# A change to a kernel

A Trainium2 kernel in Tile. Each change is traced through the code before it is run; then its result is given, and at the end why.

## The inputs

From the reference program:

~~~python
kernel_name = 'mk_recurrent_d2_jaxref_r8_4f5700'
~~~

The reference program's inputs, by name, type and shape:

~~~text
L0_attn_x: float32 [16, 256, 128]
L0_attn_Wq: float32 [128, 512]
L0_attn_Wk: float32 [128, 512]
L0_attn_Wv: float32 [128, 128]
L0_attn_Wg: float32 [128, 128]
L0_attn_Wgk1: float32 [128, 16]
L0_attn_Wgk2: float32 [16, 512]
L0_attn_bgk2: float32 [512]
L0_attn_Wo: float32 [128, 128]
L0_attn_gnw: float32 [32]
L0_ffn_Wg: float32 [8, 128]
L0_ffn_W1: float32 [8, 512, 128]
L0_ffn_b1: float32 [8, 512]
L0_ffn_Wo: float32 [128, 256]
L0_ffn_bo: float32 [128]
L1_attn_w_qkv: float32 [128, 384]
L1_attn_w_proj: float32 [128, 128]
L1_ffn_router_w: float32 [16, 128]
L1_ffn_router_bias: float32 [16]
L1_ffn_bank_mag: float32 [16, 128, 256]
L1_ffn_bank_freq: float32 [16, 128, 256]
L1_ffn_bank_phase: float32 [16, 256]
L1_ffn_bank_down: float32 [16, 256, 128]
L1_ffn_norm_w: float32 [128]
~~~

## The kernel

This version passes the check below. Parts that the changes do not touch are left out, as marked.

~~~python
import itertools
import math
from contextlib import ExitStack
import concourse.bass as bass
# ... lines 5 to 11 stand in the diff
AF = mybir.ActivationFunctionType
ALU = mybir.AluOpType
AX = mybir.AxisListType
PSUM = bass.MemoryType.PSUM
P = 128
D = 128
SEQ = 256
CH = 64
BT = 512
NTL = BT // P
NSQ = BT // SEQ
GH, DK, DV = 4, 128, 32
LOW = 16
E0, H0 = 8, 256
AH, AD = 16, 8
E1, H1 = 16, 256
CPB = 8
CP0 = 4
NCH1 = E1 * H1 // P
NT32 = 4096 // P
SLT0 = (2 * 4096 + E0 * (P - 1)) // P
# ... lines 33 to 40 stand in the diff
NEG = -3.0e38
INV2PI = 1.0 / (2.0 * math.pi)
TWOPI = 6.283185
MAGIC = 12582912.0
LN_EXP = "natural_log_exp_and_others"
TRIG = "silu_and_others"
def bc(ap, shape):
    return ap.to_broadcast(shape)
def ib(ap, n):
    s = list(ap.shape)
    return ap.unsqueeze(len(s)).to_broadcast(s + [n])
# ... lines 52 to 59 left out
):
    nc = tc.nc
    NT = x.shape[0]
    NB = NT // BT
    cst = ctx.enter_context(tc.tile_pool(name="cst", bufs=1, side="left"))
    xv = x.rearrange("(b t p) d -> b p t d", p=P, t=NTL)
    ov = out.rearrange("(b t p) d -> b p t d", p=P, t=NTL)
    xs = [cst.tile([P, NTL, D], F32, tag=f"x{b}", name=f"x{b}") for b in range(NB)]
    xnx = [cst.tile([P, NTL, DX], F32, tag=f"xnx{b}", name=f"xnx{b}") for b in range(NB)]
    xns = [t[:, :, 0:D] for t in xnx]
    xnTs = [cst.tile([P, BT], F32, tag=f"xnT{b}", name=f"xnT{b}") for b in range(NB)]
    s_sbs = xns
    nc.sync.dma_start(xs[0], xv[0])
    c0 = ctx.enter_context(ExitStack())
    w0p = c0.enter_context(tc.tile_pool(name="wl0", bufs=1, side="right"))
    sb_wq = w0p.tile([P, GH * DK], F32, name="sb_wq")
    sb_wk = w0p.tile([P, GH * DK], F32, name="sb_wk")
    sb_wvg = w0p.tile([P, 2 * D], F32, name="sb_wvg")
    sb_wgk1 = w0p.tile([P, GH * 32], F32, name="sb_wgk1")
    sb_wgk2 = w0p.tile([P, DK], F32, name="sb_wgk2")
    sb_wo = w0p.tile([P, D], F32, name="sb_wo")
# ... lines 81 to 103 left out
    ident = cst.tile([P, P], F32, name="ident")
    make_identity(nc, ident)
    upper = cst.tile([P, P], F32, name="upper")
    make_upper_triangular(nc, upper, val=1.0, diag=True)
    causal = cst.tile([P, P], F32, name="causal")
    make_causal_mask(nc, causal, mask_val=NEG)
    rev = cst.tile([P, 16], F32, name="rev")
    nc.gpsimd.iota(rev, pattern=[[-1, 16]], base=16, channel_multiplier=0, allow_small_or_imprecise_dtypes=True)
    enum = cst.tile([P, 16], F32, name="enum")
    nc.gpsimd.iota(enum, pattern=[[1, 16]], base=0, channel_multiplier=0, allow_small_or_imprecise_dtypes=True)
    hmask = cst.tile([P, 4], F32, name="hmask")
    nc.vector.tensor_reduce(
        hmask, ident.rearrange("p (r j d) -> p j r d", r=4, j=4), AX.XY, ALU.add
    )
    one16 = cst.tile([P, 1], F32, name="one16")
# ... lines 119 to 124 stand in the diff
    nc.gpsimd.memset(rmask, 1.0)
    nc.gpsimd.memset(rmask[:, 0 : 2 * BT : CH], 0.0)
    blk = w0p.tile([P, P], F32, name="blk")
    nc.gpsimd.memset(blk, 0.0)
    for h in range(GH):
        nc.gpsimd.memset(blk[h * DV : (h + 1) * DV, h * DV : (h + 1) * DV], 1.0 / DV)
    rm32 = cst.tile([P, E1 * NT32], F32, name="rm32")
    nc.gpsimd.memset(rm32, 1.0)
    nc.gpsimd.memset(rm32[:, 0 : E1 * NT32 : NT32], 0.0)
    ups = cst.tile([P, P], F32, name="ups")
    make_upper_triangular(nc, ups, val=1.0, diag=False)
# ... lines 136 to 147 left out
    padrows = [cst.tile([P, slt], F32, name=f"padrow{lay}") for lay, slt in ((0, SLT0), (1, SLT))]
    dram = ctx.enter_context(tc.tile_pool(name="dram", bufs=1, space=bass.MemoryType.DRAM))
    pad = cst.tile([P, DX], F32, name="pad")
    nc.vector.memset(pad, 0.0)
    xsds, yds, fills = [], [], []
    for lay, slt in ((0, SLT0), (1, SLT)):
        xsds.append(dram.tile([slt * P, DX], F32, name=f"xsd{lay}"))
        yds.append(dram.tile([2 * 4096 + slt * P, D], F32, name=f"yd{lay}"))
# ... lines 156 to 158 left out
    SYNC = mybir.DependencyInfo(mybir.DependencyClass.Sync, mybir.DependencyReason.DATA)
    bank = dram.tile([E1, P, WROW], F32, name="bank")
# ... lines 161 to 173 left out
    def rsqrt_(out_, var, mul, eps):
        nc.gpsimd.tensor_scalar(out_, var, mul, eps, ALU.mult, ALU.add)
        nc.gpsimd.tensor_tensor(out_, out_, mhalf[:, : out_.free_size()], ALU.pow)
    def layernorm_T(pool, ps, xb, xnT, xn):
        mv = pool.tile([P, NTL, 2], F32, tag="mv", name="mv")
        for t in range(NTL):
            st = pool.tile([P, 6], F32, tag="st", name="st")
            nc.vector.bn_stats(st, xb[:, t, :])
            nc.vector.bn_aggr(mv[:, t, :], st)
        rs = pool.tile([P, NTL], F32, tag="rs", name="rs")
        rsqrt_(rs, mv[:, :, 1], 1.0, 1e-5)
        pt = ps.tile([P, NTL, P], F32, tag="ps", name="pt")
        for t in range(NTL):
            nc.vector.tensor_scalar(
                xn[:, t, :], xb[:, t, :], mv[:, t, 0:1], rs[:, t : t + 1], ALU.subtract, ALU.mult
            )
            nc.tensor.transpose(pt[:, t, :], xn[:, t, :], ident)
        nc.scalar.copy(xnT, pt.rearrange("p t k -> p (t k)"))
    def top_one(pool, s, ne, oh, m):
        nc.vector.tensor_reduce(m, s, AX.X, ALU.max)
        cand = pool.tile([P, NT32, ne], F32, tag="rt_c", name="rt_c")
        nc.vector.tensor_tensor(cand, s, ib(m, ne), ALU.is_equal)
        nc.vector.tensor_tensor(
            cand, cand, bc(rev[:, 16 - ne : 16].unsqueeze(1), [P, NT32, ne]), ALU.mult
        )
# ... lines 199 to 205 stand in the diff
        tv1 = pool.tile([P, NT32], F32, tag="rt_t1", name="rt_t1")
        tv2 = pool.tile([P, NT32], F32, tag="rt_t2", name="rt_t2")
        ohs = [pool.tile([P, NT32, ne], F32, tag=f"rt_oh{c}", name=f"rt_oh{c}") for c in range(2)]
        if lay == 0:
            nc.vector.tensor_reduce(tv1, sc, AX.X, ALU.max)
            nc.vector.tensor_tensor(sc, sc, ib(tv1, ne), ALU.subtract)
            nc.scalar.activation(sc, sc, AF.Exp)
# ... lines 213 to 220 stand in the diff
            nc.vector.tensor_scalar(w1_, w1_, 1e-9, None, ALU.add)
            nc.vector.reciprocal(w2_, w1_)
            nc.vector.tensor_tensor(w1_, tv1, w2_, ALU.mult)
            nc.vector.tensor_tensor(w2_, tv2, w2_, ALU.mult)
        else:
            nc.vector.tensor_tensor(w2_, tv2, tv1, ALU.subtract)
            nc.scalar.activation(w2_, w2_, AF.Exp)
            nc.vector.tensor_scalar(w1_, w2_, 1.0, None, ALU.add)
            nc.vector.reciprocal(w1_, w1_)
            nc.vector.tensor_tensor(w2_, w2_, w1_, ALU.mult)
        yield
        msk = pool.tile([P, ne, NT32], F32, tag="rt_c", name="msk")
        nc.vector.tensor_tensor(msk.rearrange("p e n -> p n e"), ohs[0], ohs[1], ALU.add)
        cin = pool.tile([P, ne, NT32], F32, tag="rt_cin", name="cin")
        nc.vector.tensor_tensor_scan(
# ... lines 236 to 245 stand in the diff
        inc = pool.tile([P, ne], F32, tag="rt_inc", name="rt_inc")
        nc.vector.tensor_tensor_scan(inc, ones[:, :ne], nt, 0.0, ALU.mult, ALU.add)
        base = pool.tile([P, ne], F32, tag="rt_base", name="rt_base")
# ... lines 249 to 257 stand in the diff
        for c in range(2):
            nc.vector.tensor_tensor(ohs[c], slot.rearrange("p e n -> p n e"), ohs[c], ALU.mult)
            dsf = pool.tile([P, NT32], F32, tag="rt_d", name="rt_d")
            nc.vector.tensor_reduce(dsf, ohs[c], AX.X, ALU.add)
            di = cst.tile([P, NT32], I32, tag=f"rt_di{c}", name=f"rt_di{lay}{c}")
            nc.vector.tensor_copy(di, dsf)
            dst.append(di)
        yield
        ge = pool.tile([P, slt, ne], F32, tag="rt_ge", name="rt_ge")
# ... lines 267 to 281 left out
        yield
        for c in range(2):
            for b in range(NB):
                nc.gpsimd.tensor_copy(xnx[b][:, :, D:DX], ext[:, c, b * NTL : (b + 1) * NTL, :])
                for t in range(NTL):
                    put = nc.gpsimd.indirect_dma_start(
                        out=xsd, out_offset=bass.IndirectOffsetOnAxis(ap=dst[c][:, b * NTL + t : b * NTL + t + 1], axis=0),
                        in_=xnx[b][:, t, :], in_offset=None,
                    )
# ... lines 291 to 297 stand in the diff
        got = nc.sync.dma_start(xg, xsds[lay][j0 * P : (j0 + n) * P, :].rearrange("(j p) d -> p j d", p=P))
        for put in puts[lay]:
            tc.add_manual_dep(got.ins, put.name, SYNC, reason="rows in slots")
        if after is not None:
            tc.add_manual_dep(got.ins, after, SYNC, reason="behind the gated blocks")
# ... lines 303 to 317 stand in the diff
            r0 = c * 4096 + b * BT
            got = nc.sync.dma_start(gg[:, c], yds[lay][r0 : r0 + BT, :].rearrange("(t p) d -> p t d", p=P))
            for give in gives[lay]:
                tc.add_manual_dep(got.ins, give.name, SYNC, reason="results in rows")
        return gg
    def tile_expert(emap, j, ne):
        return nc.values_load(
            emap[0:1, j : j + 1], engines=[mybir.EngineType.SP], min_val=0, max_val=ne - 1,
            skip_runtime_bounds_check_because="clamped to the experts",
        )
    sc1 = cst.tile([P, NT32, E1], F32, name="sc1")
    emap0 = cst.tile([1, SLT0], I32, name="emap0")
    emap1 = cst.tile([1, SLT], I32, name="emap1")
    w1p = ctx.enter_context(tc.tile_pool(name="wl1", bufs=1, side="left"))
    sb_wr = w1p.tile([P, E1], F32, name="sb_wr")
# ... lines 333 to 338 stand in the diff
        hp = cg.enter_context(tc.tile_pool(name="ghp", bufs=2, side="right"))
        rt = cg.enter_context(tc.tile_pool(name="grt", bufs=1, side="right"))
        p2 = cg.enter_context(tc.tile_pool(name="gp2", bufs=2, space=PSUM))
        ps = cg.enter_context(tc.tile_pool(name="gps", bufs=3, space=PSUM))
        pa = cg.enter_context(tc.tile_pool(name="gpa", bufs=1, space=PSUM))
# ... lines 344 to 349 left out
        held, vcopies = {}, []
        sc0 = rt.tile([P, NT32, E0], F32, name="sc0")
        def scores(b, w, out_, ne, bias=None):
            pl = ps.tile([P, NTL, ne], F32, tag="ps", name="plg")
            for t in range(NTL):
                nc.tensor.matmul(pl[:, t, :], xnTs[b][:, t * P : (t + 1) * P], w, start=True, stop=True)
            o = out_[:, b * NTL : (b + 1) * NTL, :]
            if bias is None:
                nc.scalar.copy(o, pl)
            else:
                nc.vector.tensor_tensor(o, pl, bc(bias.unsqueeze(1), [P, NTL, ne]), ALU.add)
        def decays(b):
            xnT, s_sb = xnTs[b], s_sbs[b]
            p_low = ps.tile([P, BT], F32, tag="ps", name="p_low")
# ... lines 364 to 419 left out
            pv = ps.tile([P, NTL, D], F32, tag="ps", name="pv")
# ... lines 421 to 423 left out
            pg = ps.tile([P, BT], F32, tag="ps", name="pg")
# ... lines 425 to 433 left out
        def mixed(b):
            qg, kk, kg, v, sg, s_sb = held.pop(b)
            po = pa.tile([P, BT], F32, tag="po", name="po")
            for s in range(NSQ):
                for t in (2 * s, 2 * s + 1):
                    pA = ps.tile([P, GH, P], F32, tag="ps", name="pA")
# ... lines 440 to 443 left out
                pf = ps.tile([P, GH, P], F32, tag="ps", name="pf0")
# ... lines 445 to 466 left out
            sq = wk_.tile([P, BT], F32, tag="sq", name="sq")
            nc.scalar.activation(sq, po, AF.Square)
            pss = ps.tile([P, BT], F32, tag="ps", name="pss")
# ... lines 470 to 472 left out
            yT = wk_.tile([P, BT], F32, tag="sq", name="yT")
# ... lines 474 to 476 left out
            p_s = ps.tile([P, NTL, D], F32, tag="ps", name="p_s")
# ... lines 478 to 481 left out
        def experts0():
            for j0 in range(0, SLT0, CP0):
                n = min(CP0, SLT0 - j0)
                xg, di = slots_in(hp, "xg0", 0, j0, n, vcopies[min(FIRST + j0 * SPAN // SLT0, len(vcopies) - 1)].name)
                wts, nbs = [], []
                for j in range(j0, j0 + n):
                    reg = tile_expert(emap0, j, E0)
                    wt = hp.tile([P, 2 * H0], F32, tag="wt0", name="wt0", bufs=5)
# ... lines 490 to 494 left out
                pt = ps.tile([P, CP0, P], F32, tag="ps", name="pxt0")
# ... lines 496 to 501 left out
                for i0 in range(0, n, 2):
                    m = min(2, n - i0)
                    pf = p2.tile([P, 2, 4, P], F32, tag="p2", name="pf0")
# ... lines 505 to 525 left out
                    gts.append(gt)
                    yield
                pe = ps.tile([P, CP0, D], F32, tag="ps", name="pe0")
                for i in range(n):
                    for c in range(2):
                        nc.tensor.matmul(
                            pe[:, i, :], gts[i // 2][:, i % 2, c, :], sb_wo0[:, c, :], start=(c == 0), stop=(c == 1)
                        )
# ... lines 534 to 555 stand in the diff
            yield
        def gated():
            for b in range(NB + 1):
                both = [decays(b)] if b < NB else []
                both += [mixed(b - 1)] if b else []
                while both:
                    for g in list(both):
                        if next(g, both) is both:
                            both.remove(g)
                        else:
                            yield
        for _ in norms(0):
# ... lines 568 to 571 left out
        tiles = experts0()
        main = gated()
        for _ in main:
            for _ in range(2):
                if next(first, tiles) is tiles:
                    break
            done = len(vcopies) - 1 - FIRST
            if done >= 0:
                for _ in range(PACE):
                    next(tiles, None)
        for _ in first:
            pass
        for _ in tiles:
# ... lines 585 to 604 stand in the diff
        for name, c0_ in (("q", 0), ("k", D)):
            wa = kp.tile([P, 4, 32], F32, name=f"w{name}a")
            wb = kp.tile([P, 4, 32], F32, name=f"w{name}b")
            for w_, lo, n_, w0 in ((wa, 0, 24, c0_), (wb, 0, 8, c0_ + 12 * AD)):
                nc.vector.memset(w_, 0.0)
                nc.vector.tensor_copy(
                    w_[:, :, lo : lo + n_], sb_wqkv[:, w0 : w0 + 4 * n_].rearrange("p (s r) -> p s r", s=4)
                )
            sb_wqk.append((wa.rearrange("p s r -> p (s r)"), wb.rearrange("p s r -> p (s r)")))
        (wqA, wqB), (wkA, wkB) = sb_wqk
        mrow = kp.tile([P, 4], F32, name="mrow")
        nc.vector.tensor_reduce(
            mrow, ident.rearrange("p (s r) -> p r s", s=4)[:, 24:28, :], AX.X, ALU.add
        )
        qmask = kp.tile([P, 4], F32, name="qmask")
        nc.vector.tensor_tensor(qmask[:, 0:3], hmask[:, 0:3], mrow[:, 0:3], ALU.add)
        nc.vector.tensor_tensor(qmask[:, 3:4], hmask[:, 0:1], mrow[:, 3:4], ALU.add)
        identb = kp.tile([P, P], BF16, name="identb")
        nc.vector.tensor_copy(identb, ident)
# ... lines 624 to 630 stand in the diff
            nc.vector.memset(ng, 0.0)
            negms.append(ng)
        for i in range(2):
            va = kp.tile([P, NTL, 4, 32], F32, name=f"va{i}")
            vb = kp.tile([P, NTL, 4, 32], F32, name=f"vb{i}")
            nc.gpsimd.memset(va, 1.0)
            nc.gpsimd.memset(vb, 1.0)
            vas.append(va)
            vbs.append(vb)
        def attention():
            NQ = NT32
            kept, qms, prs, yxs, ys, yTs, mxs = ({} for _ in range(7))
            def setup(b):
                xnT = xnTs[b]
                qT, kT = [None, None], [None, None]
                km = wk_.tile([P, 3, BT], F32, tag="km", name="km")
                kept[b] = (qT, kT, km, vas[b % 2], vbs[b % 2])
                def q_part(i, w_):
                    pq = ps.tile([P, BT], F32, tag="ps", name="pq1")
# ... lines 650 to 652 left out
                def k_part(i, w_):
                    pk = ps.tile([P, BT], F32, tag="ps", name="pk1")
                    nc.tensor.matmul(pk, w_, xnT, start=True, stop=True)
                    kT[i] = wk_.tile([P, BT], F32, tag=f"kT{i}", name=f"kT{i}")
# ... lines 657 to 661 left out
                    pv = ps.tile([P, NTL, D], F32, tag="ps", name="pv1")
# ... lines 663 to 675 left out
            def scores_q(i, u, kt):
                b, t = i // NTL, i % NTL
                qT, kT, km, _, _ = kept[b]
                qi = t % 2
                tq = slice(t * P, (t + 1) * P)
                tk = slice((t - qi + kt) * P, (t - qi + kt + 1) * P)
                diag = kt == qi
                S = pS.tile([P, 2, 4, P], F32, tag="S", name="Sq")
                if diag:
                    for c in range(2):
                        nc.tensor.matmul(S[:, c], identb, mq, start=True, stop=False, skip_group_check=True)
                for part in range(2):
                    for c in range(2):
                        r = slice(32 * (2 * u + c), 32 * (2 * u + c) + 32)
                        out_, rhs = (
                            (S[:, c, 0:3, :], km[r, :, tk]) if part == 0 else (S[:, c, 3, :], kT[1][r, tk])
                        )
                        nc.tensor.matmul(out_, qT[part][r, tq], rhs, start=not diag, stop=True, skip_group_check=True)
                    yield
                ng = negms[i % 3][:, 2 * u : 2 * u + 2, 24:28]
                if diag and qi:
                    mxs[u] = wk_.tile([P, 2, 4], F32, tag="mx", name="mx", bufs=4)
                    nc.vector.tensor_reduce(mxs[u], S, AX.X, ALU.max, negate=True)
                else:
                    nc.vector.tensor_reduce(ng, S, AX.X, ALU.max, negate=True)
                    if qi:
                        nc.vector.tensor_tensor(ng, ng, mxs.pop(u), ALU.min)
            def scores_k(i, u, kt, after):
                b, t = i // NTL, i % NTL
                _, kT, _, _, _ = kept[b]
                qi, qm = t % 2, qms[i]
                if kt not in prs.setdefault(i, {}):
                    prs[i][kt] = wk_.tile([P, 4, 4, P], F32, tag="pr", name="pr", bufs=3)
# ... lines 709 to 732 stand in the diff
                    gens = [g for g in gens if next(g, g) is not g]
            def queries(i):
                b, t = i // NTL, i % NTL
                tq = slice(t * P, (t + 1) * P)
                ng = negms[i % 3].rearrange("p s r -> p (s r)")
                pq = ps.tile([P, 2, P], F32, tag="ps", name="pqm")
                nc.tensor.matmul(pq, ng, ident2, start=True, stop=False, skip_group_check=True)
                nc.tensor.matmul(pq[:, 0, :], wqA, xnTs[b][:, tq], start=False, stop=True, skip_group_check=True)
                nc.tensor.matmul(pq[:, 1, :], wqB, xnTs[b][:, tq], start=False, stop=True, skip_group_check=True)
                qm = wk_.tile([P, 4, P], F32, tag="qm", name="qm")
# ... lines 743 to 747 left out
            def weighted(i):
                b, t = i // NTL, i % NTL
                _, _, _, va, vb = kept[b]
                qi, pr = t % 2, prs.pop(i)
# ... lines 752 to 764 left out
            def normed(i):
                b, t = i // NTL, i % NTL
                yt = yxs.pop(i)
                pt = ps.tile([P, 4, P], F32, tag="ps", name="pyt1")
# ... lines 769 to 780 left out
            def turned(b):
                yf = ys.pop(b).rearrange("p t j s d -> p t (j s d)")
                pt = ps.tile([P, NTL, P], F32, tag="ps", name="pyT1")
                for t in range(NTL):
                    nc.tensor.transpose(pt[:, t, :], yf[:, t, :], ident)
                yTs[b] = wk_.tile([P, NTL, P], F32, tag="yT", name="yT1", bufs=1)
                nc.scalar.copy(yTs[b], pt)
            def projected(b):
                yT = yTs.pop(b)
                p_s = ps.tile([P, NTL, D], F32, tag="ps", name="p_s1")
                for t in range(NTL):
                    nc.tensor.matmul(p_s[:, t, :], yT[:, t, :], sb_wproj, start=True, stop=True)
                nc.scalar.copy(s_sbs[b], p_s)
            for f in setup(0):
                yield 0, f
            for i in range(NQ + 6):
                fill = []
                if 0 <= i - 1 < NQ:
                    fill.append(lambda i=i: queries(i - 1))
                if 0 <= i - 3 < NQ:
                    fill.append(lambda i=i: weighted(i - 3))
                if 0 <= i - 4 < NQ:
                    fill.append(lambda i=i: normed(i - 4))
                if i >= 8 and i % NTL == 0:
                    fill.insert(0, lambda i=i: turned(i // NTL - 2))
                if i >= 8 and i % NTL == 1:
                    fill.insert(0, lambda i=i: projected(i // NTL - 2))
                if i % NTL == 2 and i // NTL + 1 < NB:
                    pend = setup(i // NTL + 1)
                    fill += [pend.pop(0) for _ in range(2)]
                if i % NTL == 3 and i // NTL + 1 < NB:
                    fill += pend
                if i < NQ + 2:
                    qi = i % 2
# ... lines 815 to 821 stand in the diff
                        for f in fill[:k]:
                            yield 0, f
                        del fill[:k]
                for f in fill:
# ... lines 826 to 838 stand in the diff
                xgT = hp.tile([P, 4, P], F32, tag="xgT", name="xgT", bufs=3)
# ... lines 840 to 897 stand in the diff
                        nc.tensor.matmul(
                            pe[:, i - i0, :], ths[i // 2][:, 2 * (i % 2) + c, :],
                            wts[i][:, 2 * H1 + c * D : 2 * H1 + (c + 1) * D], start=(c == 0), stop=(c == 1),
                        )
# ... lines 902 to 974 stand in the diff
    a = {k: np.asarray(v) for k, v in i.items()}
    arr = {
        "x": a["L0_attn_x"].reshape(-1, D),
        "wq": a["L0_attn_Wq"],
        "wk": a["L0_attn_Wk"],
        "wvg": np.concatenate([a["L0_attn_Wv"], a["L0_attn_Wg"]], axis=1),
        "wgk1": a["L0_attn_Wgk1"],
        "wgk2b": np.concatenate([a["L0_attn_Wgk2"], a["L0_attn_bgk2"][None, :]], axis=0),
# ... lines 983 to 1015 left out
~~~

## The check

Each version is built for the chip and then run in the instruction-level simulator with its race detector on. The run must end, and the outputs must be finite and agree with the reference within bounds. A version can fail by a data race, a semaphore race, a deadlock, NaN or inf, wrong values, a read of memory that it has not written, or a refusal by the build. The simulator fills memory that was never written with NaN and refuses most reads of bytes that still belong to an earlier tile. Tile gives a tile its slot at its first write; tiles of one tag take their slots in the order in which the code first writes them, while other ready work may be reordered; a deadlock over slots is found when the kernel is built.

## Change 1, to the kernel above

~~~diff
--- before.py
+++ after.py
@@ -5,7 +5,7 @@
 import concourse.tile as tile
 from concourse import mybir
 from concourse._compat import with_exitstack
-from concourse.masks import make_causal_mask, make_identity, make_upper_triangular
+from concourse.masks import make_causal_mask, make_identity, make_lower_triangular, make_upper_triangular
 F32 = mybir.dt.float32
 I32 = mybir.dt.int32
 BF16 = mybir.dt.bfloat16
@@ -33,8 +33,7 @@
 SLT = (2 * 4096 + E1 * (P - 1)) // P
 DX = D + 2
 WROW = 2 * H1 + 2 * D + 2
-AHEAD = 9
-FILL = 3
+FILL = 2
 FIRST = 2
 SPAN = 5
 PACE = 1
@@ -119,6 +118,8 @@
     nc.vector.tensor_reduce(one16, ident.rearrange("p (s r) -> p r s", s=4)[:, LOW : LOW + 1, :], AX.X, ALU.add)
     eps5 = cst.tile([P, 1], F32, name="eps5")
     nc.gpsimd.memset(eps5, 1e-5)
+    eps6 = cst.tile([P, 1], F32, name="eps6")
+    nc.gpsimd.memset(eps6, 1e-6)
     mhalf = cst.tile([P, 16], F32, name="mhalf")
     nc.gpsimd.memset(mhalf, -0.5)
     rmask = w0p.tile([P, 2 * BT], F32, name="rmask")
@@ -199,7 +200,7 @@
         cm = pool.tile([P, NT32], F32, tag="rt_m", name="rt_m")
         nc.vector.tensor_reduce(cm, cand, AX.X, ALU.max)
         nc.vector.tensor_tensor(oh, cand, ib(cm, ne), ALU.is_equal)
-    def route(pool, ps, sc, ne, slt, lay, emap):
+    def route(pool, ps, sc, ne, slt, lay, emap, tag="ps"):
         xsd = xsds[lay]
         w_ = pool.tile([P, 2, NT32], F32, tag="rt_w", name="rt_w")
         w1_, w2_ = w_[:, 0, :], w_[:, 1, :]
@@ -213,8 +214,10 @@
             nc.vector.tensor_reduce(tv1, sc, AX.X, ALU.add)
             nc.vector.reciprocal(tv1, tv1)
             nc.vector.tensor_tensor(sc, sc, ib(tv1, ne), ALU.mult)
+        yield
         top_one(pool, sc, ne, ohs[0], tv1)
         nc.vector.scalar_tensor_tensor(sc, ohs[0], -2.0 if lay == 0 else NEG, sc, ALU.mult, ALU.add)
+        yield
         top_one(pool, sc, ne, ohs[1], tv2)
         if lay == 0:
             nc.vector.tensor_tensor(w1_, tv1, tv2, ALU.add)
@@ -236,10 +239,11 @@
             cin.rearrange("p e n -> p (e n)"), rm32[:, : ne * NT32], msk.rearrange("p e n -> p (e n)"), 0.0,
             ALU.mult, ALU.add,
         )
-        pc = ps.tile([P, ne], F32, tag="ps", name="pc")
+        pc = ps.tile([P, ne], F32, tag=tag, name="pc")
         nc.tensor.matmul(pc, ones, cin[:, :, NT32 - 1], start=True, stop=True)
         cnt = pool.tile([P, ne], F32, tag="rt_cnt", name="rt_cnt")
         nc.vector.tensor_copy(cnt, pc)
+        yield
         nt = pool.tile([P, ne], F32, tag="rt_nt", name="rt_nt")
         nc.vector.tensor_scalar(nt, cnt, 63.5, 1.0 / P, ALU.add, ALU.mult)
         nc.vector.tensor_scalar(nt, nt, MAGIC, MAGIC, ALU.add, ALU.subtract)
@@ -249,9 +253,10 @@
         nc.vector.tensor_tensor(base, inc, nt, ALU.subtract)
         nc.vector.tensor_scalar(base, base, float(P), None, ALU.mult)
         nc.vector.tensor_tensor(cin, cin, msk, ALU.subtract)
-        rk = ps.tile([P, ne, NT32], F32, tag="ps", name="rk")
+        rk = ps.tile([P, ne, NT32], F32, tag=tag, name="rk")
         nc.tensor.matmul(rk, ups, msk, start=True, stop=False)
         nc.tensor.matmul(rk, ones, cin, start=False, stop=True)
+        yield
         slot = pool.tile([P, ne, NT32], F32, tag="rt_cin", name="slot")
         nc.vector.tensor_tensor(slot, rk, ib(base, NT32), ALU.add)
         dst = []
@@ -291,7 +296,10 @@
                     tc.declare_no_dep(put.ins, group=f"puts{lay}", reason="rows of different slots")
                     tc.add_to_no_dep_group(f"puts{lay}", put.ins)
                     puts[lay].append(put.ins)
-                yield
+                    if lay and t % 2:
+                        yield
+                if not lay:
+                    yield
     puts, gives = ([], []), ([], [])
     def slots_in(pool, tag, lay, j0, n, after=None):
         xg = pool.tile([P, n, DX], F32, tag=tag, name=tag)
@@ -303,15 +311,14 @@
         di = pool.tile([P, n], I32, tag=tag + "i", name=tag + "i")
         nc.vector.tensor_tensor(di, xg[:, :, D], padrows[lay][:, j0 : j0 + n], ALU.add)
         return xg, di
-    def slots_out(og, di, lay, n):
-        for i in range(n):
-            give = nc.gpsimd.indirect_dma_start(
-                out=yds[lay], out_offset=bass.IndirectOffsetOnAxis(ap=di[:, i : i + 1], axis=0),
-                in_=og[:, i, :], in_offset=None,
-            )
-            tc.declare_no_dep(give.ins, group=f"gives{lay}", reason="results of different rows")
-            tc.add_to_no_dep_group(f"gives{lay}", give.ins)
-            gives[lay].append(give.ins)
+    def slot_out(og, di, lay, i):
+        give = nc.gpsimd.indirect_dma_start(
+            out=yds[lay], out_offset=bass.IndirectOffsetOnAxis(ap=di[:, i : i + 1], axis=0),
+            in_=og[:, i, :], in_offset=None,
+        )
+        tc.declare_no_dep(give.ins, group=f"gives{lay}", reason="results of different rows")
+        tc.add_to_no_dep_group(f"gives{lay}", give.ins)
+        gives[lay].append(give.ins)
     def results(pool, lay, b, tag="gg"):
         gg = pool.tile([P, 2, NTL, D], F32, tag=tag, name="gg")
         for c in range(2):
@@ -333,6 +340,15 @@
     sb_br = w1p.tile([P, E1], F32, name="sb_br")
     nc.sync.dma_start(sb_wr, wr)
     nc.gpsimd.dma_start(sb_br, br.partition_broadcast(P))
+    sb_wqkv = w1p.tile([P, 3 * D], F32, name="sb_wqkv")
+    sb_wproj = w1p.tile([P, D], F32, name="sb_wproj")
+    sb_nw = w1p.tile([P, D], F32, name="sb_nw")
+    nc.sync.dma_start(sb_wqkv, wqkv)
+    wpa = wproj[0 : 12 * AD, :].rearrange("(s j d) c -> j s d c", s=4, d=AD)
+    for j in range(3):
+        nc.sync.dma_start(sb_wproj[32 * j : 32 * j + 32, :], wpa[j])
+    nc.sync.dma_start(sb_wproj[96:P, :], wproj[12 * AD :, :])
+    nc.gpsimd.dma_start(sb_nw, normw.partition_broadcast(P))
     with ExitStack() as cg:
         big = cg.enter_context(tc.tile_pool(name="gbig", bufs=2, side="right"))
         wk_ = cg.enter_context(tc.tile_pool(name="gwk", bufs=2, side="right"))
@@ -534,22 +550,9 @@
                 og = hp.tile([P, CP0, D], F32, tag="og0", name="og0")
                 nc.vector.tensor_tensor(og[:, :n, :], pe[:, :n, :], bc(sb_bo.unsqueeze(1), [P, n, D]), ALU.add)
                 nc.vector.tensor_tensor(og[:, :n, :], og[:, :n, :], ib(xg[:, :, D + 1], D), ALU.mult)
-                slots_out(og, di, 0, n)
+                for i in range(n):
+                    slot_out(og, di, 0, i)
                 yield
-        def combine(b):
-            gg = results(rt, 0, b)
-            acc = hp.tile([P, NTL, D], F32, tag="acc", name="acc", bufs=1)
-            nc.vector.tensor_tensor(acc, gg[:, 0], gg[:, 1], ALU.add)
-            sl = hp.tile([P, NTL, D], F32, tag="sl", name="sl", bufs=1)
-            nc.scalar.activation(sl, acc, AF.Exp, scale=-1.0)
-            nc.scalar.activation(sl, sl, AF.Ln, bias=1.0)
-            nc.scalar.activation(sl, sl, AF.Exp, scale=-1.0)
-            nc.vector.tensor_tensor(sl, sl, acc, ALU.mult)
-            nc.vector.tensor_tensor(sl, sl, s_sbs[b], ALU.mult)
-            nc.vector.tensor_tensor(xs[b], xs[b], sl, ALU.add)
-            layernorm_T(wk_, ps, xs[b], xnTs[b], xns[b])
-            scores(b, sb_wr, sc1, E1, sb_br)
-            yield
         def norms(b):
             layernorm_T(wk_, ps, xs[b], xnTs[b], xns[b])
             scores(b, sb_wg0, sc0, E0)
@@ -585,20 +588,8 @@
             pass
         for i, copy_ in enumerate(late):
             tc.add_manual_dep(copy_.ins, vcopies[3 + i // 2].name, SYNC, reason="after the loads")
-        for b in range(NB):
-            for _ in combine(b):
-                pass
     c0.close()
     scale = 1.0 / math.sqrt(AD)
-    sb_wqkv = w1p.tile([P, 3 * D], F32, name="sb_wqkv")
-    sb_wproj = w1p.tile([P, D], F32, name="sb_wproj")
-    sb_nw = w1p.tile([P, D], F32, name="sb_nw")
-    nc.sync.dma_start(sb_wqkv, wqkv)
-    wpa = wproj[0 : 12 * AD, :].rearrange("(s j d) c -> j s d c", s=4, d=AD)
-    for j in range(3):
-        nc.sync.dma_start(sb_wproj[32 * j : 32 * j + 32, :], wpa[j])
-    nc.sync.dma_start(sb_wproj[96:P, :], wproj[12 * AD :, :])
-    nc.gpsimd.dma_start(sb_nw, normw.partition_broadcast(P))
     with ExitStack() as c1:
         kp = c1.enter_context(tc.tile_pool(name="l1keep", bufs=1))
         sb_wqk = []
@@ -624,7 +615,11 @@
         mq = kp.tile([P, P], BF16, name="mq")
         nc.vector.tensor_copy(mq, causal)
         ident2 = bc(ident.unsqueeze(1), [P, 2, P])
-        mq = bc(mq.unsqueeze(1), [P, 4, P])
+        causT = kp.tile([P, P], F32, name="causT")
+        make_lower_triangular(nc, causT, val=NEG, diag=False)
+        mk = kp.tile([P, P], BF16, name="mk")
+        nc.vector.tensor_copy(mk, causT)
+        mq, mk = (bc(m.unsqueeze(1), [P, 4, P]) for m in (mq, mk))
         negms, vas, vbs = [], [], []
         for i in range(3):
             ng = kp.tile([P, 4, 32], F32, name=f"negm{i}")
@@ -709,24 +704,29 @@
                 pr = prs[i][kt][:, 2 * u : 2 * u + 2]
                 tk = slice((t - qi + kt) * P, (t - qi + kt + 1) * P)
                 S = pS.tile([P, 2, 4, P], F32, tag="S", name="Sk")
+                adds = kt == qi and not busy["experts"]
+                if adds:
+                    for c in range(2):
+                        nc.tensor.matmul(S[:, c], identb, mk, start=True, stop=False, skip_group_check=True)
                 for part in range(2):
                     for c in range(2):
                         r = slice(32 * (2 * u + c), 32 * (2 * u + c) + 32)
                         j = slice(0, 3) if part == 0 else slice(3, 4)
                         nc.tensor.matmul(
-                            S[:, c, j, :], kT[part][r, tk], qm[r, j, :], start=True, stop=True, skip_group_check=True
+                            S[:, c, j, :], kT[part][r, tk], qm[r, j, :], start=not adds, stop=True,
+                            skip_group_check=True,
                         )
                     yield
                 def exps():
                     nc.scalar.activation(pr, S, AF.Exp, scale=scale)
-                    if kt == qi:
+                    if kt == qi and not adds:
                         pr_ = pr.rearrange("p s j q -> p (s j) q")
                         nc.gpsimd.affine_select(
                             pr_, pr_, pattern=[[0, 8], [1, P]], compare_op=ALU.is_ge, fill=0.0, base=0,
                             channel_multiplier=-1,
                         )
                 after.append(exps)
-            def scores(i, i2, u, kt, after):
+            def both(i, i2, u, kt, after):
                 gens = [scores_q(i, u, kt)] if i < NQ else []
                 gens += [scores_k(i2, 1 - u, kt, after)] if 0 <= i2 < NQ else []
                 while gens:
@@ -815,7 +815,7 @@
                     units = [(u, kt) for kt in range(qi, -1, -1) for u in range(2)]
                     for n, (u, kt) in enumerate(units):
                         after = []
-                        yield 0, lambda: scores(i, i - 2, u, kt, after)
+                        yield 0, lambda: both(i, i - 2, u, kt, after)
                         for f in after:
                             yield 1, f
                         k = -(-len(fill) // (len(units) - n))
@@ -826,13 +826,58 @@
                     yield 0, f
                 qms.pop(i - 2, None)
                 yield 2, None
-        def experts(tiles, regs, fill):
-            j0 = tiles[0]
-            xg, di = slots_in(hp, "xg", 1, j0, len(tiles))
-            wts, vs, ths = [], [], []
-            xgTs = []
-            for i0 in range(0, len(tiles), 4):
-                n4 = min(4, len(tiles) - i0)
+        def combined(b):
+            gg = results(cmb, 0, b)
+            acc = cmb.tile([P, NTL, D], F32, tag="acc", name="acc", bufs=2)
+            nc.vector.tensor_tensor(acc, gg[:, 0], gg[:, 1], ALU.add)
+            sl = cmb.tile([P, NTL, D], F32, tag="sl", name="sl", bufs=2)
+            nc.scalar.activation(sl, acc, AF.Exp, scale=-1.0)
+            nc.scalar.activation(sl, sl, AF.Ln, bias=1.0)
+            nc.scalar.activation(sl, sl, AF.Exp, scale=-1.0)
+            nc.vector.tensor_tensor(acc, acc, s_sbs[b], ALU.mult)
+            yield
+            nc.vector.tensor_tensor(sl, sl, acc, ALU.mult)
+            nc.vector.tensor_tensor(xs[b], xs[b], sl, ALU.add)
+            mv = cmb.tile([P, NTL, 2], F32, tag="mv", name="mv", bufs=2)
+            for t in range(NTL):
+                st = cmb.tile([P, 6], F32, tag="st", name="st", bufs=2)
+                nc.vector.bn_stats(st, xs[b][:, t, :])
+                nc.vector.bn_aggr(mv[:, t, :], st)
+            rs = cmb.tile([P, NTL], F32, tag="rs", name="rs", bufs=2)
+            nc.scalar.activation(rs, mv[:, :, 1], AF.Ln, bias=eps5)
+            nc.scalar.activation(rs, rs, AF.Exp, scale=-0.5)
+            yield
+            pt = pf_.tile([P, NTL, P], F32, tag="pf", name="pt1")
+            for t in range(NTL):
+                nc.vector.tensor_scalar(
+                    xns[b][:, t, :], xs[b][:, t, :], mv[:, t, 0:1], rs[:, t : t + 1], ALU.subtract, ALU.mult
+                )
+                nc.tensor.transpose(pt[:, t, :], xns[b][:, t, :], ident)
+            nc.scalar.copy(xnTs[b], pt.rearrange("p t k -> p (t k)"))
+            yield
+            pl = pf_.tile([P, NTL, E1], F32, tag="pf", name="plg1")
+            for t in range(NTL):
+                nc.tensor.matmul(pl[:, t, :], xnTs[b][:, t * P : (t + 1) * P], sb_wr, start=True, stop=True)
+            nc.vector.tensor_tensor(
+                sc1[:, b * NTL : (b + 1) * NTL, :], pl, bc(sb_br.unsqueeze(1), [P, NTL, E1]), ALU.add
+            )
+            yield
+        def slots(j0, n):
+            wts = []
+            for j in range(j0, j0 + n):
+                reg = tile_expert(emap1, j, E1)
+                wt = hp.tile([P, WROW], F32, tag="wt", name="wt", bufs=CPB + 1)
+                nc.sync.dma_start(wt, bank[bass.ds(reg, 1)].rearrange("e p w -> p (e w)"))
+                wts.append(wt)
+            xg = hp.tile([P, n, DX], F32, tag="xg", name="xg")
+            got = nc.sync.dma_start(xg, xsds[1][j0 * P : (j0 + n) * P, :].rearrange("(j p) d -> p j d", p=P))
+            for put in puts[1]:
+                tc.add_manual_dep(got.ins, put.name, SYNC, reason="rows in slots")
+            return wts, xg
+        def experts(j0, n, wts, xg, fill):
+            vs, ths, xgTs = [], [], []
+            for i0 in range(0, n, 4):
+                n4 = min(4, n - i0)
                 pt = pf_.tile([P, 4, P], F32, tag="pf", name="pxt")
                 for i in range(n4):
                     nc.tensor.transpose(pt[:, i, :], xg[:, i0 + i, 0:D], ident)
@@ -840,58 +885,60 @@
                 nc.scalar.copy(xgT[:, 0:n4, :], pt[:, 0:n4, :])
                 xgTs.append(xgT)
                 fill(1)
-            for i, j in enumerate(tiles):
-                wt = hp.tile([P, WROW], F32, tag="wt", name="wt", bufs=CPB + 1)
-                nc.sync.dma_start(wt, bank[bass.ds(regs[j], 1)].rearrange("e p w -> p (e w)"))
-                wts.append(wt)
-            for i0 in range(0, len(tiles), 2):
-                n2 = min(2, len(tiles) - i0)
+            for i0 in range(0, n, 2):
+                m = 2 * min(2, n - i0)
                 pf = pf_.tile([P, 4, P], F32, tag="pf", name="pf")
-                for k in range(2 * n2):
+                for k in range(m):
                     i, c = i0 + k // 2, k % 2
                     nc.tensor.matmul(
                         pf[:, k, :], wts[i][:, c * P : (c + 1) * P], xgTs[i // 4][:, i % 4, :], start=True, stop=True
                     )
                 z = hp.tile([P, 4, P], F32, tag="z", name="z", bufs=2)
-                n = 2 * n2
-                nc.scalar.activation(z[:, :n, :], pf[:, :n, :], AF.Abs)
-                nc.scalar.activation(z[:, :n, :], z[:, :n, :], AF.Exp, scale=-1.0)
-                nc.scalar.activation(z[:, :n, :], z[:, :n, :], AF.Ln, bias=1.0)
-                nc.vector.scalar_tensor_tensor(z[:, :n, :], pf[:, :n, :], 0.0, z[:, :n, :], ALU.max, ALU.add)
+                nc.scalar.activation(z[:, :m, :], pf[:, :m, :], AF.Abs)
+                nc.scalar.activation(z[:, :m, :], z[:, :m, :], AF.Exp, scale=-1.0)
+                nc.scalar.activation(z[:, :m, :], z[:, :m, :], AF.Ln, bias=1.0)
+                fill(1)
+                nc.vector.scalar_tensor_tensor(z[:, :m, :], pf[:, :m, :], 0.0, z[:, :m, :], ALU.max, ALU.add)
                 v = hp.tile([P, 4, P], F32, tag="v", name="vt", bufs=CPB // 2 + 1)
-                for k in range(n):
-                    nc.vector.tensor_scalar(
-                        v[:, k, :], z[:, k, :], INV2PI, wts[i0 + k // 2][:, WROW - 2 + k % 2 : WROW - 1 + k % 2],
-                        ALU.mult, ALU.add,
+                for i in range(m // 2):
+                    ks = slice(2 * i, 2 * i + 2)
+                    nc.vector.scalar_tensor_tensor(
+                        v[:, ks, :], z[:, ks, :], INV2PI, ib(wts[i0 + i][:, WROW - 2 :], P), ALU.mult, ALU.add
                     )
-                nc.vector.tensor_scalar(z[:, :n, :], v[:, :n, :], MAGIC, MAGIC, ALU.add, ALU.subtract)
-                nc.vector.tensor_tensor(v[:, :n, :], v[:, :n, :], z[:, :n, :], ALU.subtract)
+                nc.vector.tensor_scalar(z[:, :m, :], v[:, :m, :], MAGIC, MAGIC, ALU.add, ALU.subtract)
+                nc.vector.tensor_tensor(v[:, :m, :], v[:, :m, :], z[:, :m, :], ALU.subtract)
                 vs.append(v)
-                fill(FILL)
+                fill(FILL - 1)
             nc.scalar.preload_act_table_set(TRIG)
-            for i0 in range(0, len(tiles), 2):
-                n = 2 * min(2, len(tiles) - i0)
+            for i0 in range(0, n, 2):
+                m = 2 * min(2, n - i0)
                 pm = pf_.tile([P, 4, P], F32, tag="pf", name="pm")
-                for k in range(n):
+                for k in range(m):
                     i, c = i0 + k // 2, k % 2
                     nc.tensor.matmul(
                         pm[:, k, :], wts[i][:, H1 + c * P : H1 + (c + 1) * P], xgTs[i // 4][:, i % 4, :],
                         start=True, stop=True,
                     )
                 th = hp.tile([P, 4, P], F32, tag="th", name="th", bufs=CPB // 2 + 1)
-                nc.scalar.activation(th[:, :n, :], pm[:, :n, :], AF.Tanh)
+                nc.scalar.activation(th[:, :m, :], pm[:, :m, :], AF.Tanh)
                 ths.append(th)
                 fill(1, False)
-            for i0 in range(0, len(tiles), 2):
-                n = 2 * min(2, len(tiles) - i0)
+            for i0 in range(0, n, 2):
+                m = 2 * min(2, n - i0)
+                v = vs[i0 // 2]
+                nc.scalar.activation(v[:, :m, :], v[:, :m, :], AF.Sin, scale=TWOPI)
+            nc.scalar.preload_act_table_set(LN_EXP)
+            fill(1)
+            for i0 in range(0, n, 2):
+                m = 2 * min(2, n - i0)
                 v, th = vs[i0 // 2], ths[i0 // 2]
-                nc.scalar.activation(v[:, :n, :], v[:, :n, :], AF.Sin, scale=TWOPI)
-                nc.vector.tensor_tensor(th[:, :n, :], th[:, :n, :], v[:, :n, :], ALU.mult)
-            nc.scalar.preload_act_table_set(LN_EXP)
-            og = hp.tile([P, len(tiles), D], F32, tag="og", name="og", bufs=1)
-            for i0 in range(0, len(tiles), 4):
-                n4 = min(4, len(tiles) - i0)
-                fill(2)
+                nc.vector.tensor_tensor(th[:, :m, :], th[:, :m, :], v[:, :m, :], ALU.mult)
+            di = hp.tile([P, n], I32, tag="xgi", name="xgi")
+            nc.vector.tensor_tensor(di, xg[:, :, D], padrows[1][:, j0 : j0 + n], ALU.add)
+            og = hp.tile([P, n, D], F32, tag="og", name="og", bufs=1)
+            for i0 in range(0, n, 4):
+                n4 = min(4, n - i0)
+                fill(1)
                 pe = pf_.tile([P, 4, D], F32, tag="pf", name="pe1")
                 for i in range(i0, i0 + n4):
                     for c in range(2):
@@ -902,73 +949,86 @@
                 nc.vector.tensor_tensor(
                     og[:, i0 : i0 + n4, :], pe[:, 0:n4, :], ib(xg[:, i0 : i0 + n4, D + 1], D), ALU.mult
                 )
-            slots_out(og, di, 1, len(tiles))
-        def finish(b):
+                given.extend((og, di, i) for i in range(i0, i0 + n4))
+        def give(k):
+            for og, di, i in given[:k]:
+                slot_out(og, di, 1, i)
+            del given[:k]
+        def finished(b):
             gg = results(wk_, 1, b, "km")
+            yield
             acc = wk_.tile([P, NTL, D], F32, tag="qT0", name="acc1")
             nc.vector.tensor_tensor(acc, gg[:, 0], gg[:, 1], ALU.add)
             sq = wk_.tile([P, NTL, D], F32, tag="kT0", name="sq1")
-            nc.vector.tensor_tensor(sq, acc, acc, ALU.mult)
             ss = wk_.tile([P, NTL], F32, tag="ss", name="ss1")
-            nc.vector.tensor_reduce(ss, sq, AX.X, ALU.add)
-            rs = wk_.tile([P, NTL], F32, tag="rso", name="rso1")
-            rsqrt_(rs, ss, 1.0 / D, 1e-6)
+            for t in range(NTL):
+                nc.scalar.activation(sq[:, t, :], acc[:, t, :], AF.Square, accum_out=ss[:, t : t + 1])
+            nc.scalar.activation(ss, ss, AF.Ln, bias=eps6, scale=1.0 / D)
+            nc.scalar.activation(ss, ss, AF.Exp, scale=-0.5)
+            yield
             for t in range(NTL):
                 nc.vector.scalar_tensor_tensor(
-                    acc[:, t, :], acc[:, t, :], rs[:, t : t + 1], sb_nw, ALU.mult, ALU.mult
+                    acc[:, t, :], acc[:, t, :], ss[:, t : t + 1], sb_nw, ALU.mult, ALU.mult
                 )
             nc.scalar.activation(sq, acc, AF.Exp, scale=-1.0)
             nc.scalar.activation(sq, sq, AF.Ln, bias=1.0)
             nc.scalar.activation(sq, sq, AF.Exp, scale=-1.0)
             nc.vector.tensor_tensor(acc, acc, s_sbs[b], ALU.mult)
+            yield
             nc.vector.tensor_tensor(sq, sq, acc, ALU.mult)
             nc.vector.tensor_tensor(sq, xs[b], sq, ALU.add)
             nc.sync.dma_start(ov[b], sq)
-        rt = c1.enter_context(ExitStack())
-        rtp = rt.enter_context(tc.tile_pool(name="rt1", bufs=1))
-        rps = rt.enter_context(tc.tile_pool(name="rt1ps", bufs=2, space=PSUM))
-        with tc.manual_schedule(engines={mybir.EngineType.Activation, mybir.EngineType.PE}):
-            nc.scalar.preload_act_table_set(LN_EXP)
-            for _ in route(rtp, rps, sc1, E1, SLT, 1, emap1):
-                pass
-            rt.close()
-            wk_ = c1.enter_context(tc.tile_pool(name="l1wk", bufs=2))
-            hp = c1.enter_context(tc.tile_pool(name="l1h", bufs=2))
-            pS = c1.enter_context(tc.tile_pool(name="l1pS", bufs=2, space=PSUM))
-            ps = c1.enter_context(tc.tile_pool(name="l1ps", bufs=1, space=PSUM))
-            pp = c1.enter_context(tc.tile_pool(name="l1pp", bufs=1, space=PSUM))
-            pf_ = c1.enter_context(tc.tile_pool(name="l1pf", bufs=2, space=PSUM))
-            pieces = attention()
-            ahead = []
-            def fill(n, exps=True):
-                k = 0
-                while k < n:
-                    kind, f = ahead.pop() if ahead else next(pieces, (3, None))
-                    if kind == 3:
-                        return False
-                    if kind == 1 and not exps:
-                        ahead.append((kind, f))
-                        return True
-                    if f is not None:
-                        f()
-                    k += kind == 0
-                return True
-            steps = 0
-            while steps < AHEAD:
-                kind, f = next(pieces)
+            yield
+        def staged(gens, lag=1):
+            gens, live = list(gens), []
+            while gens or live:
+                if gens:
+                    live.append(gens.pop(0))
+                live = [g for g in live if next(g, g) is not g]
+                yield
+        wk_ = c1.enter_context(tc.tile_pool(name="l1wk", bufs=2))
+        pS = c1.enter_context(tc.tile_pool(name="l1pS", bufs=2, space=PSUM))
+        ps = c1.enter_context(tc.tile_pool(name="l1ps", bufs=1, space=PSUM))
+        pp = c1.enter_context(tc.tile_pool(name="l1pp", bufs=1, space=PSUM))
+        pf_ = c1.enter_context(tc.tile_pool(name="l1pf", bufs=2, space=PSUM))
+        pieces, ahead, given, busy = attention(), [], [], {"experts": False}
+        def fill(n, exps=True):
+            k = 0
+            while k < n:
+                give(1)
+                kind, f = ahead.pop() if ahead else next(pieces, (3, None))
+                if kind == 3:
+                    return False
+                if kind == 1 and not exps:
+                    ahead.append((kind, f))
+                    return True
                 if f is not None:
                     f()
-                steps += kind == 2
-            regs = [None] * SLT
-            for j0 in range(0, SLT, CPB):
-                tiles = list(range(j0, min(j0 + CPB, SLT)))
-                for j in tiles:
-                    regs[j] = tile_expert(emap1, j, E1)
-                experts(tiles, regs, fill)
-            while fill(1):
+                k += kind == 0
+            return True
+        ET = mybir.EngineType
+        with tc.manual_schedule(engines={ET.Activation, ET.PE, ET.DVE, ET.SP}):
+            nc.scalar.preload_act_table_set(LN_EXP)
+            with tc.tile_pool(name="cmb", bufs=1) as cmb:
+                for i, _ in enumerate(staged([combined(b) for b in range(NB)])):
+                    if i >= 4:
+                        fill(4)
+                for _ in route(cmb, pf_, sc1, E1, SLT, 1, emap1, "pf"):
+                    fill(1)
+            hp = c1.enter_context(tc.tile_pool(name="l1h", bufs=2))
+            batches = [(j0, min(CPB, SLT - j0)) for j0 in range(0, SLT, CPB)]
+            busy["experts"] = True
+            got = slots(*batches[0])
+            for k, (j0, n) in enumerate(batches):
+                experts(j0, n, *got, fill)
+                if k + 1 < len(batches):
+                    got = slots(*batches[k + 1])
+            give(len(given))
+            ends = staged([finished(b) for b in range(NB)])
+            while fill(3):
+                next(ends, None)
+            for _ in ends:
                 pass
-            for b in range(NB):
-                finish(b)
 _OUT = ((16, 256, 128), "float32")
 def _laid_out(i):
     import numpy as np
~~~

### Trace

**1. Hunks in order.**
- Import of `make_lower_triangular`; `AHEAD` removed; `FILL` goes 3 to 2; `eps6` is written.
- `route` gains yields and a `tag` argument for `pc` and `rk`; layer-1 puts yield after every odd `t`.
- `slots_out` becomes `slot_out`, one row tile per call.
- Layer-1 weight tiles move earlier into `w1p`.
- `combine` leaves the gated phase and becomes the staged `combined` in pool `cmb`, with PSUM tag `pf`.
- `mk` is added, and `scores_k` may mask by matmul.
- `experts` takes its loads from `slots` and queues its outputs in `given`.
- `finish` becomes the staged `finished`, in tags `km`, `qT0`, `kT0`, `ss` of `wk_`.
- The driver puts ACT, PE, DVE and SP under `manual_schedule`, so those engines keep the code's order.

**2. PSUM.** `pS` is 2 x 4 KiB = 4 banks, `ps` 1, `pp` 1 (its tiles are left out), `pf_` 2. That makes 8. `rk` is 16*32*4 = 2048 B, one bank. `pc` is read by `tensor_copy(cnt, pc)` before the yield, and attention's printed tiles do not use `pf`. This closes.

**3. `mk`.** In `Sk` the partition is the key and the free axis the query. Keys above the query must drop, which is the strict lower triangle, `diag=False`. -3.0e38 fits bf16. The first matmul covers all 512 columns of bank `S[:, c]` with `start=True`, and the later ones add with `start=False`. The PSUM page of the Trainium skill states that rule: bits set by the first matmul make later ones accumulate. `adds` is local to each generator, so its `exps` agrees with it. Fine.

**4. `combined`.** Does the norm destroy s before use? `acc * s_sbs[b]` stands in stage 1, and `xns[b]` is written in stage 3. With older generators run first, `acc`, `sl`, `mv` and `rs` each need two slots and have two. The single `gg` is consumed in the stage that loads it. `xnTs[0]` is written at step 2 and filling starts after step 4. `eps5` and `eps6` are written in `cst` beforehand. Closed.

**5. Does attention overwrite `xnx` before the puts read it?** `s_sbs` is `xns`, a view of `xnx`, and `projected(b)` writes it. Staging 8 generators of 4 yields gives 12 steps, of which i = 4..11 call `fill(4)`: 32 pieces. The printed route yields give about 7 more before the puts. The put for c=1, b=0 comes after 16 put yields, near piece 56. Attention pieces, taking `setup` as 5 (two q, two k, one v; its return is left out): setup 5, then i=0..8 give 2, 5, 5, 9 or 10, 5, 7, 7, 10, 6, so about 61. `projected(0)` is near piece 63, and `projected(1)` falls near 80, after all puts at about 71. The order holds with a small margin.

**6. `og`, `bufs=1`.** Are the old rows given before the new write? After a batch, 8 entries less one give leaves 7 in `given`. Before the next `og` write, `fill` is called 2 + 8 + 4 + 1 + 1 times, each giving at least one. All 7 are traced first.

**7. `wt`, 9 slots.** `slots(*batches[k + 1])` comes after the whole of `experts(k)`, so all readers of the old tiles are already traced. `xg` has 2 slots, and its old `given` entries concern `og` and `di` only. `di` has 2 slots. Closed.

**8. `finished` alongside attention.** The driver is `while fill(3): next(ends, None)`. The former loop ran `while fill(1): pass` to the end before `finish`. How much attention is left when `ends` begins?
- Total kind-0 pieces: setup 8*5 = 40; units for i < 34 are 17*2 + 17*4 = 102; queries, weighted and normed 96; turned and projected 16. The sum is 254.
- Consumed before experts, by the printed yields: 32 + 7 + 32 = 71.
- SLT = 10224 // 128 = 79, so 10 batches. Each has 2 + 4*2 + 1 + 2 = 13 ordinary fills, 130 in all. That is 201.
- Each batch also has four `fill(1, False)`. Once a scores unit has run, `exps` of kind 1 is next, and every further such call returns without a piece. Units alternate with the fillers, so about one piece per batch is got, not four.
- Remaining, on the printed yields: at most 53, at least 13, and about 40 by this pattern.

**9. Tail of attention, counted from the end.** i=34..37 hold 5 pieces, i=33 holds 7, i=32 6, i=31 7, i=30 5, i=29 8. With about 40 left, the point is near i = 28 or 29. `scores_k(31)` runs at i=33 and reads `kT[0]` of block 7 in its last unit, with 5 pieces to go.

**10. Slots of `kT0`.** `kT[i] = wk_.tile([P, BT], F32, tag=f"kT{i}", ...)` has no `bufs`, so there are 2 slots, holding blocks 6 and 7. In `ends`:
- step 0, after 3 pieces: `gg0` in `km`. Block 6's `km` is last read at i=27, so it is free.
- step 1, after 6: `sq0` in `kT0`. Block 6's `kT0` is last read at i=29 by `scores_k(27)`. `gg1` may use `gg0`'s slot.
- step 2, after 9: g0's stage 3, then g1's stage 2 writes `sq1`. The slots hold `sq0`, live until its `dma_start(ov[0], sq)` at step 3, and block 7's `kT0`, live until i=33.

At step 2 about 31 pieces remain, far above the 5 needed.

**11. Can the write wait harmlessly?** The first write of `sq1` is `nc.scalar.activation(sq[:, t, :], ..., AF.Square, ...)` on ACT, in fixed order. It needs `sq0` released, which needs g0's stage 4, traced later. Or it needs block 7's `kT0` released, which needs PE's `scores_k(31)`. That matmul needs `Sk` slots freed by `nc.scalar.activation(pr, S, AF.Exp, ...)`, which stands behind the Square on ACT. Both ways form a cycle. `acc1` in `qT0` looks alike: `acc0` is still needed by stage 4, and block 7's q is read until i=31. Its allocation line is left out.

**12. Could the count escape?** `sq1` is safe only if at most 14 pieces remain after experts. That needs nearly all 40 `False` fills to yield a piece, which step 8 contradicts, or some 25 unseen extra pieces consumed.

**13. Weighing.** Values and PSUM hold on the printed lines. The slot cycle in `kT0` depends on fixed queue order and would be met when the kernel is built, before any simulated run. The uncertainty is the left-out setup and route yields. Forecast: deadlock over slots.

Verdict before the run: it deadlocks (chance of passing: 27 in 100).

### Result

The version deadlocked.

~~~text
DeadlockException: Deadlock detected!
Tile sq1_9037 (needed by I-9039, InstActivation from kernel.py::965) is waiting for a slot of tag 'kT0' of pool 'l1wk' (bufs=2); all of that tag's slots are held by kT0_7844, kT0_8694.
Tile gg_9103 (needed by I-9104, InstDMACopy from kernel.py::326) is waiting for a slot of tag 'km' of pool 'l1wk' (bufs=2); all of that tag's slots are held by gg_9045, km_8507.
Tile Sk_9076 (needed by I-9077, InstMatmult from kernel.py::715) is waiting for a slot of tag 'S' of pool 'l1pS' (bufs=2); all of that tag's slots are held by Sk_9054, Sq_9071.
If the tiles on a line above must be live at the same time, raise bufs= for their tag or give some of them another tag.
  line 1072, in kernel: with tile.TileContext(nc) as tc:
~~~

## Trying a fix

Steps 9 to 11 found it: `sq1_9037` waits while `kT0_7844` and `kT0_8694`, both attention keys, hold `kT0`; `gg_9103` and `Sk_9076` wait likewise. Repair: finish in idle `hp` tags, and start each block only after `projected(b)`, which the interleave could also overtake.

~~~diff
--- before.py
+++ after.py
@@ -788,4 +788,5 @@
             def projected(b):
                 yT = yTs.pop(b)
+                busy[b] = True
                 p_s = ps.tile([P, NTL, D], F32, tag="ps", name="p_s1")
                 for t in range(NTL):
@@ -956,9 +957,11 @@
             del given[:k]
         def finished(b):
-            gg = results(wk_, 1, b, "km")
-            yield
-            acc = wk_.tile([P, NTL, D], F32, tag="qT0", name="acc1")
+            while not busy.get(b):
+                yield
+            gg = results(hp, 1, b, "xg")
+            yield
+            acc = hp.tile([P, NTL, D], F32, tag="v", name="acc1", bufs=CPB // 2 + 1)
             nc.vector.tensor_tensor(acc, gg[:, 0], gg[:, 1], ALU.add)
-            sq = wk_.tile([P, NTL, D], F32, tag="kT0", name="sq1")
+            sq = hp.tile([P, NTL, D], F32, tag="th", name="sq1", bufs=CPB // 2 + 1)
             ss = wk_.tile([P, NTL], F32, tag="ss", name="ss1")
             for t in range(NTL):
~~~

All readers of `xg`, `v` and `th` are traced before `ends`, so those slots free without attention. `gg` needs 4096 of 4160 bytes; the others fit exactly, so no space is added. With about 40 pieces left, block 7 would have read `s_sbs` near piece 30, before `projected(7)`; the gate stops that. Older generators run first, so two `gg` and two `ss` suffice. The margin of step 5 and the left-out lines remain risks. Chance of passing: 77 in 100.

The patched version passed the check.

The run confirms that the patched version builds and passes; it was not run on a chip. The patch cures the fault and keeps the staged endings, giving up only the starts before `projected(b)`. Neither hunk was tested alone. "wait likewise" is loose: `Sk_9076` waits for tag `S`, held by no key. Draining attention before `ends` would also mend it, without the overlap. Step 5's margin rests on left-out lines.

## Why change 1 failed

The rule comes from the code: `manual_schedule` keeps ACT and PE in traced order, so a first write on one of these engines must not wait for a reader that itself needs work traced behind that write. A second rule concerns data: `finished(b)` must be traced after `projected(b)` writes `s_sbs[b]`, or it takes the older values. Before the change `while fill(1)` traced all of attention before any `finish(b)`, which kept both rules.

On a chip. The build stops while the instructions are being ordered, so no program exists and nothing reaches a chip.

The trace in hindsight. The forecast of a deadlock was right. Steps 9 and 11 decided it: tags shared with attention, fixed ACT order, and the `Sk` slots freed behind the Square.

Step 10 is false in granting "`sq0` in `kT0`" at step 1. By the trace's own figures 40 - 6 = 34 pieces remain. After i=29 come 5+7+6+7+5 = 30, so only 4 of its 8 pieces are done and two `scores_k(27)` units still read block 6's keys. Step 11's "first write of `sq1`", meaning g1's, is thus one `finished` call late.

The result settles the doubt of step 12. The other totals recount correctly: 254 and 130, and 71 on the printed yields. Setup's 5 pieces rested on left-out lines.

Step 5 is false in placing `projected(1)` "near 80". It is traced at i=13, and i=9 to 12 give 8+7+10+6 = 31 pieces, so it falls near 63 + 31 = 94. The conclusion of step 5 stands, since the puts end at about 71.

Step 4 is false in saying that `acc`, `sl`, `mv` and `rs` each need two slots. Within a step the older generator makes its last reads of them before the younger one writes its own, so one slot each would do. That they have two does no harm.

The trace did not raise the early read of `s_sbs[7]` by `finished(7)`. With 40 pieces left the same holds for block 6: `finished(6)` would read `s_sbs[6]` after piece 27, and `projected(6)` is piece 30. No run showed either; the gate on `busy` in the patched version rules both out.

To carry over. When epilogue tiles borrow a live phase's tags and are interleaved with it under a fixed engine order, check for each borrowed slot, starting with the first borrower, that the old tile's last reader is already traced or can run without anything that stands behind the borrowing write. Check too that each interleaved reader comes after the piece that writes its data.
